# Tidying the fused attention kernel: a semaphore of the GPSIMD image preparation, weight operand names on the tensor engine, and the bank slice of the score exponentials

A Trainium2 kernel in raw Bass, reviewed for correctness before it was run.

## The reference

~~~python
import numpy as np
import jax
import jax.numpy as jnp
def _softmax(x, axis=-1):
    return jax.nn.softmax(x, axis=axis)
def _gelu(x):
    return jax.nn.gelu(x, approximate=True)
def _silu(x):
    return jax.nn.silu(x)
def _sigmoid(x):
    return jax.nn.sigmoid(x)
def _layernorm(x, axis=-1, eps=1e-5):
    m = jnp.mean(x, axis=axis, keepdims=True)
    v = jnp.var(x, axis=axis, keepdims=True)
    return (x - m) / jnp.sqrt(v + eps)
def _scatter_add(tgt, idx, src, axis=0):
    return tgt.at[idx].add(src)
def _segment_sum(src, seg, n):
    return jax.ops.segment_sum(src, seg, n)
kernel_name = 'mk_conv_seq_d1_conv_nhwc256_c97385'
def setup_inputs(seed: int = 0):
    np.random.seed(seed)
    _w = jnp.asarray
    def _rec_inputs():
        import jax
        import jax.numpy as jnp
        _gk = jax.random.key(seed)
        x = -0.0005207 + 1.001 * jax.random.normal(jax.random.fold_in(_gk, 1), (8, 32, 32, 256), jnp.float32)
        return x
    x = _rec_inputs()
    def _L0_conv_setup():
        import jax, jax.numpy as jnp
        import numpy as np
        N_CHANNELS = 256
        N_HEADS = 4
        key = jax.random.key(seed)
        k_x, k_qkv, k_out, k_b = jax.random.split(key, 4)
        C, h = (N_CHANNELS, N_HEADS)
        x = jax.random.normal(k_x, (8, 32, 32, C), dtype=jnp.float32)
        W_qkv = jax.random.normal(k_qkv, (C, h * C * 3), dtype=jnp.float32) * C ** (-0.5)
        W_out = jax.random.normal(k_out, (h * C, C), dtype=jnp.float32) * (h * C) ** (-0.5)
        b_out = jnp.zeros((C,), dtype=jnp.float32)
        return {'x': x, 'W_qkv': W_qkv, 'W_out': W_out, 'b_out': b_out}
    _L0_conv_all = _L0_conv_setup()
    _L0_conv_in = {k: v for k, v in _L0_conv_all.items() if k in ('W_qkv', 'W_out', 'b_out', )}
    del _L0_conv_all
    return {
        "x": x,
        "L0_conv_W_qkv": _L0_conv_in["W_qkv"],
        "L0_conv_W_out": _L0_conv_in["W_out"],
        "L0_conv_b_out": _L0_conv_in["b_out"],
    }
def reference(x, L0_conv_W_qkv, L0_conv_W_out, L0_conv_b_out):
    import jax
    import jax.numpy as jnp
    def _L0_conv_ref(x, W_qkv, W_out, b_out):
        import jax, jax.numpy as jnp
        import numpy as np
        N_CHANNELS = 256
        N_HEADS = 4
        B, H, W, C = x.shape
        h = W_qkv.shape[1] // (3 * C)
        scale = C ** (-0.5)
        xf = x.reshape(B, -1, C)
        qkv = jnp.einsum('bnc,cd->bnd', xf, W_qkv)
        qkv = qkv.reshape(B, -1, h, 3 * C)
        q, k, v = jnp.split(qkv, 3, axis=-1)
        atten = jnp.einsum('bihd,bjhd->bijh', q, k) * scale
        atten = jax.nn.softmax(atten, axis=2)
        res = jnp.einsum('bijh,bjhd->bihd', atten, v)
        res = res.reshape(B, -1, h * C)
        res = jnp.einsum('bnd,dc->bnc', res, W_out) + b_out
        res = res + xf
        return res.reshape(B, H, W, C)
    def _gn(v, G=32, eps=1e-5):
        B_, H_, W_, C_ = v.shape
        g = v.reshape(B_, H_, W_, G, C_ // G)
        m = jnp.mean(g, axis=(1, 2, 4), keepdims=True)
        s = jnp.var(g, axis=(1, 2, 4), keepdims=True)
        return ((g - m) / jnp.sqrt(s + eps)).reshape(v.shape)
    def _ln_c(v, eps=1e-6):
        m = jnp.mean(v, axis=-1, keepdims=True)
        s = jnp.var(v, axis=-1, keepdims=True)
        return (v - m) / jnp.sqrt(s + eps)
    def _ln_t(v, eps=1e-5):
        m = jnp.mean(v, axis=-1, keepdims=True)
        s = jnp.var(v, axis=-1, keepdims=True)
        return (v - m) / jnp.sqrt(s + eps)
    def _to_tokens(v):
        B_, H_, W_, C_ = v.shape
        return v.reshape(B_, H_ * W_, C_)
    def _from_tokens(t, like):
        return t.reshape(like.shape)
    x = _L0_conv_ref(x, L0_conv_W_qkv, L0_conv_W_out, L0_conv_b_out)
    return x
_drawn_inputs = setup_inputs
def setup_inputs(seed=0):
    import zlib
    import numpy as np
    out = dict(_drawn_inputs(seed))
    spreads = {'L0_conv_b_out': (0.0, 0.1)}
    factors = {}
    for name, (base, spread) in spreads.items():
        noise = np.random.default_rng([zlib.crc32(name.encode()), seed]).standard_normal(out[name].shape)
        drawn = base * np.exp(spread * noise) if base else spread * noise
        out[name] = jnp.asarray(drawn.astype(out[name].dtype))
    for name, factor in factors.items():
        out[name] = (out[name] * factor).astype(out[name].dtype)
    return out
~~~

## The kernel before

This version passed the check below.

~~~python
from contextlib import ExitStack
import concourse.bass as bass
from concourse import mybir
ALU = mybir.AluOpType
ACT = mybir.ActivationFunctionType
AX = mybir.AxisListType
F32 = mybir.dt.float32
F16 = mybir.dt.float16
U32 = mybir.dt.uint32
P = 128
BANK = 512
S_BANK = 0
Y_BANK = 4
MISC_BANK = 6
XT_BANK = 7
PREV_BANKS = (0, 1, 6, 7)
LAST_BANKS = (2, 3, 6, 7)
TOP = 2.0 ** 14
TINY = 2.0 ** -80
EXP_MASK = 0x7F800000
LN2 = 0.6931471805599453
PROB_SHIFT = 14 * LN2
def attention(nc, x, w_qkv, w_out, b_out, out):
    B, H, W, C = x.shape
    N = H * W
    HEADS = w_out.shape[0] // C
    CT = C // P
    JT = N // P
    PAIRS = B * HEADS
    GROUP = N // 2
    GT = GROUP // P
    QUARTER = N // HEADS
    QT_TILES = QUARTER // P
    assert C == 2 * P and HEADS == 4 and N == 2 * BANK and GT == 4 and QT_TILES == 2
    Q_DOWN = 1.0 / (4 * C * TOP)
    Y_DOWN = 1.0 / (N * TOP)
    SCORE = C ** -0.5 / (Q_DOWN * TOP ** 3)
    RESULT = 1.0 / (Y_DOWN * TOP ** 2)
    with ExitStack() as ctx:
        def sb(name, shape, dt):
            return ctx.enter_context(nc.sbuf_tensor(name, shape, dt))
        def sem(name):
            return ctx.enter_context(nc.semaphore(name))
        XSIZE = CT * N
        ASIZE = HEADS * CT * C
        TILE = 2 * N
        x_res = sb("x_res", [P, B * JT * C], F32)
        x_nat = sb("x_nat", [P, 4 * XSIZE], F16)
        x_turn = sb("x_turn", [P, 4, CT, N], F16)
        probs = sb("probs", [P, 2, N], F32)
        probs_t = sb("probs_t", [P, 2, 2, JT, GROUP], F16)
        q_t = sb("q_t", [P, 2, CT, N], F16)
        y_t = sb("y_t", [P, 2, CT, GROUP], F16)
        a_w = sb("a_w", [P, 2 * ASIZE], F16)
        m_w = sb("m_w", [P, 2 * ASIZE], F16)
        wqk = sb("wqk", [P, CT, HEADS, 2 * C], F32)
        wv = sb("wv", [P, CT, HEADS, C], F32)
        wo = sb("wo", [P, HEADS * CT, C], F32)
        wqk_flat = wqk[:].rearrange("p s h n -> p (s h n)")
        probs_n = wqk_flat.bitcast(F16)[:, 0:2 * TILE].rearrange("p (a i n) -> p a i n", a=2, i=2)
        m_raw = wqk_flat[:, TILE:TILE + ASIZE]
        bias = sb("bias", [P, C], F32)
        stage = sb("stage", [P, QT_TILES * C], F32)
        raw = sb("raw", [P, QT_TILES * C], F32)
        ident = sb("ident", [P, P], F32)
        ones = sb("ones", [P, P], F32)
        spread = sb("spread", [P, 4, P], F32)
        img_max = sb("img_max", [P, B], F32)
        head_max = sb("head_max", [P, HEADS], F32)
        cols = sb("cols", [P, 32], F32)
        x_scale = sb("x_scale", [P, B], F32)
        score_scale = sb("score_scale", [P, B], F32)
        neg_scale = sb("neg_scale", [P, B], F32)
        x_power = sb("x_power", [P, B], F32)
        res_scale = sb("res_scale", [P, B], F32)
        res_m = sb("res_m", [P, 1], F32)
        pool_scale = sb("pool_scale", [P, 1], F32)
        exp_scale = sb("exp_scale", [P, 2], F32)
        row_max = sb("row_max", [P, 2], F32)
        exp_bias = sb("exp_bias", [P, 2], F32)
        row_sum = sb("row_sum", [P, 2, GT], F32)
        row_inv = sb("row_inv", [P, 2, GT], F32)
        row_fac = sb("row_fac", [P, 2, GT], F32)
        ps = ctx.enter_context(nc.psum_tensor("ps", [P, 8, BANK], F32))
        pt32 = probs_t[:].rearrange("p a b j i -> p (a b j i)").bitcast(F32)
        w_turn = pt32[:, 0:3 * HEADS * CT * C].rearrange("p (m h s c) -> p m h s c", m=3, h=HEADS, s=CT)
        stage0 = pt32[:, 3 * HEADS * CT * C:3 * HEADS * CT * C + JT * C]
        def col(i):
            return cols[:, i:i + 1]
        A0, M0, XF0, XO0, TMP = 0, 4, 8, 12, 16
        A_SCALE, M_SCALE = A0 + 3, M0 + 3
        FIRST = 2
        w_in = [sem(f"w_in{h}") for h in range(HEADS)]
        wv_in = sem("wv_in")
        x_in = [sem(f"x_in{b}") for b in range(B)]
        wo_in, bias_in, stored = sem("wo_in"), sem("bias_in"), sem("stored")
        const_ready = sem("const_ready")
        w_kept_act, w_kept_dve = sem("w_kept_act"), sem("w_kept_dve")
        a_made, m_made = sem("a_made"), sem("m_made")
        a_high, a_split = sem("a_high"), sem("a_split")
        m_kept, m_high, m_split = sem("m_kept"), sem("m_high"), sem("m_split")
        m_scaled_ready = sem("m_scaled_ready")
        wv_turned, wv_kept = sem("wv_turned"), sem("wv_kept")
        spread_ready, spread_turned = sem("spread_ready"), sem("spread_turned")
        a_scale_ready, m_scale_ready = sem("a_scale_ready"), sem("m_scale_ready")
        res_ready = sem("res_ready")
        x_scale_ready = sem("x_scale_ready")
        pool_scale_ready = sem("pool_scale_ready")
        stage0_ready = sem("stage0_ready")
        dve_chain = sem("dve_chain")
        scores_made = sem("scores_made")
        y_made = sem("y_made")
        q_made = sem("q_made")
        out_made = sem("out_made")
        x_turned = sem("x_turned")
        probs_ready = sem("probs_ready")
        probs_high = sem("probs_high")
        y_high = sem("y_high")
        q_high = sem("q_high")
        xt_high = sem("xt_high")
        max_ready = sem("max_ready")
        exp_bias_ready = sem("exp_bias_ready")
        probs_split = sem("probs_split")
        y_split = sem("y_split")
        q_split = sem("q_split")
        xt_split = sem("xt_split")
        inv_ready = sem("inv_ready")
        fac_ready = sem("fac_ready")
        added = sem("added")
        probs_turned = [sem(f"probs_turned{i}") for i in range(2)]
        stage_ready = sem("stage_ready")
        raw_ready = sem("raw_ready")
        pool_chain = sem("pool_chain")
        xn_high = sem("xn_high")
        xn_split = sem("xn_split")
        turns_begun = sem("turns_begun")
        w_turned = sem("w_turned")
        x_dram = x.rearrange("b h w c -> (b h w) c").rearrange("(b t p) c -> b p t c", b=B, p=P)
        out_dram = out.rearrange("b h w c -> (b h w) c").rearrange("(g t p) c -> g p t c", g=2 * B, p=P)
        block = ctx.enter_context(nc.Block())
        @block.sync
        def _(sp):
            wsrc = w_qkv.rearrange("(s p) (h n) -> p s h n", p=P, h=HEADS)
            def load_image(b):
                dst = x_res[:, b * JT * C:(b + 1) * JT * C].rearrange("p (t c) -> p t c", c=C)
                sp.dma_start(dst, x_dram[b]).then_inc(x_in[b], 16)
            for h in range(HEADS):
                sp.dma_start(wqk[:, :, h, :], wsrc[:, :, h, 0:2 * C]).then_inc(w_in[h], 16)
                if h % 2:
                    load_image(h // 2)
            for s in range(CT):
                sp.dma_start(wv[:, s], wsrc[:, s, :, 2 * C:3 * C]).then_inc(wv_in, 16)
            sp.dma_start(wo[:], w_out.rearrange("(s p) c -> p s c", p=P)).then_inc(wo_in, 16)
            sp.dma_start(bias[:], b_out.rearrange("(a c) -> a c", a=1).broadcast_to([P, C])).then_inc(bias_in, 16)
            for b in range(FIRST, B):
                load_image(b)
            def turn_tile(k, half, t, later):
                f, parity = 2 * k + half, t % 2
                sp.wait_ge(probs_split, GT * f + t + 1)
                if t == 0 and later:
                    sp.wait_ge(y_made, 2 * (f - 2) + 2)
                sp.sem_inc(turns_begun, 1)
                dst = probs_t[:, half].rearrange("p i j q -> p (i j) q")[:, :, t * P:(t + 1) * P]
                src = probs_n[:, parity].rearrange("p i n -> p (i n)")
                sp.dma_start_transpose(dst, src).then_inc(probs_turned[parity], 16)
            def turn_pair(k, later):
                for half in range(2):
                    if half and not later:
                        sp.wait_ge(xn_split, HEADS)
                        sp.wait_ge(m_made, HEADS)
                    for t in range(GT):
                        turn_tile(k, half, t, later)
            def store(b, half):
                sp.wait_ge(added, 1 + GT * (2 * HEADS * b + 2 * HEADS - 1 + half))
                src = x_res[:, bass.ds((b * 2 + half) * GT * C, GT * C)].rearrange("p (t c) -> p t c", c=C)
                dst = out_dram[bass.ds(b * 2 + half, 1)].rearrange("g p t c -> p (g t) c")
                sp.dma_start(dst, src).then_inc(stored, 16)
            for h in range(HEADS):
                turn_pair(h, h > 0)
            with sp.Fori(1, B) as b:
                for h in range(HEADS):
                    turn_pair(HEADS * b + h, True)
                    if h == 1:
                        store(b - 1, 0)
                        store(b - 1, 1)
            store(B - 1, 0)
            store(B - 1, 1)
            sp.wait_ge(stored, 16 * 2 * B)
        @block.tensor
        def _(pe):
            def turn_weights(r, h, m):
                if r >= 4:
                    if r % 2 == 0:
                        pe.wait_ge(w_kept_act, (r - 4) // 2 + 1)
                    else:
                        pe.wait_ge(w_kept_dve, (r - 4) // 2 + 1)
                for s in range(CT):
                    for c in range(CT):
                        mm = pe.transpose(ps[:, 4 + r % 4, s * C + c * P:s * C + (c + 1) * P],
                                          wqk[:, c, h, m * C + s * P:m * C + (s + 1) * P], ident[:])
                mm.then_inc(w_turned, 1)
            def turn_v(h):
                if h == 0:
                    pe.wait_ge(wv_in, 16 * CT)
                    pe.wait_ge(q_split, CT)
                else:
                    pe.wait_ge(wv_kept, h)
                for s in range(CT):
                    for c in range(CT):
                        mm = pe.transpose(ps[:, XT_BANK, s * C + c * P:s * C + (c + 1) * P],
                                          wv[:, c, h, s * P:(s + 1) * P], ident[:])
                mm.then_inc(wv_turned, 1)
            def turn_column(i, bank):
                pe.wait_ge(spread_ready, i + 1)
                pe.transpose(ps[:, bank, 0:P], spread[:, i, :], ident[:]).then_inc(spread_turned, 1)
            def m_product(h):
                if h == 0:
                    pe.wait_ge(wo_in, 16)
                    pe.wait_ge(xt_split, HEADS)
                elif h >= 2:
                    pe.wait_ge(m_kept, h - 1)
                pe.wait_ge(wv_kept, h + 1)
                product(Y_BANK + h % 2, w_turn[:, 2, h], wo[:, h * CT:(h + 1) * CT, :], m_made)
            def product(bank, left, right, done):
                for c in range(CT):
                    for s in range(CT):
                        mm = pe.matmul(ps[:, bank, c * C:(c + 1) * C], left[:, s, c * P:(c + 1) * P],
                                       right[:, s, :], start=(s == 0), stop=(s == CT - 1))
                mm.then_inc(done, 1)
            pe.wait_ge(const_ready, 3)
            for h in range(HEADS + 1):
                if h < HEADS:
                    pe.wait_ge(w_in[h], 16)
                    turn_weights(2 * h, h, 0)
                    turn_weights(2 * h + 1, h, 1)
                if h >= 1:
                    pe.wait_ge(w_kept_act, h)
                    pe.wait_ge(w_kept_dve, h)
                    product(h - 1, w_turn[:, 0, h - 1], w_turn[:, 1, h - 1], a_made)
            turn_column(0, 4)
            turn_column(1, 5)
            pe.wait_ge(stage0_ready, 1)
            for q in range(HEADS):
                if q == 1:
                    pe.wait_ge(a_scale_ready, 1)
                for c in range(CT):
                    for j in range(QT_TILES):
                        o = (q * QT_TILES + j) * C + c * P
                        mm = pe.transpose(ps[:, 4 + q, c * QUARTER + j * P:c * QUARTER + (j + 1) * P],
                                          stage0[:, o:o + P], ident[:])
                mm.then_inc(x_turned, 1)
            a_flat, m_flat = a_w, m_w
            def parts():
                return ((0, 0), (0, 1), (1, 0))
            def q_bank(k_of, half, c2, bank=MISC_BANK):
                head = (k_of % HEADS) * (CT * C)
                par = ((k_of // HEADS) % 2) * 2
                first = True
                for c in range(CT):
                    for l, r in parts():
                        lhs = a_flat[:, bass.ds(head + (l * ASIZE + c * C + c2 * P), P)]
                        rhs = x_turn[:].rearrange("p a c n -> p (a c n)")[
                            :, bass.ds(par * (CT * N) + ((r * CT + c) * N + half * GROUP), GROUP)]
                        mm = pe.matmul(ps[:, bank, :], lhs, rhs, start=first,
                                       stop=(c == CT - 1 and (l, r) == (1, 0)))
                        first = False
                mm.then_inc(q_made, 1)
            def out_bank(k_of, pair):
                head = (k_of % HEADS) * (CT * C)
                for i in range(2):
                    q0 = (2 * pair + i) * P
                    first = True
                    for c in range(CT):
                        for l, r in parts():
                            mm = pe.matmul(ps[:, MISC_BANK, i * C:(i + 1) * C], y_t[:, l, c, q0:q0 + P],
                                           m_flat[:, bass.ds(head + (r * ASIZE + c * C), C)],
                                           start=first, stop=(c == CT - 1 and (l, r) == (1, 0)))
                            first = False
                mm.then_inc(out_made, 1)
            def last_out(q, bank, c):
                for l, r in parts():
                    o = r * ASIZE + ((HEADS - 1) * CT + c) * C
                    mm = pe.matmul(ps[:, bank, 0:C], y_t[:, l, c, q * P:(q + 1) * P], m_w[:, o:o + C],
                                   start=(c == 0 and (l, r) == (0, 0)),
                                   stop=(c == CT - 1 and (l, r) == (1, 0)))
                if c == CT - 1 and q % 2:
                    mm.then_inc(out_made, 1)
            def scores(k, half, t):
                par = ((k // HEADS) % 2) * 2
                q0 = half * GROUP + t * P
                for j in range(2):
                    first = True
                    for c in range(CT):
                        for l, r in parts():
                            rhs = x_turn[:].rearrange("p a c n -> p (a c n)")[
                                :, bass.ds(par * (CT * N) + ((r * CT + c) * N + j * BANK), BANK)]
                            mm = pe.matmul(ps[:, S_BANK + 2 * (t % 2) + j, :], q_t[:, l, c, q0:q0 + P], rhs,
                                           start=first, stop=(c == CT - 1 and (l, r) == (1, 0)))
                            first = False
                mm.then_inc(scores_made, 1)
            def weigh(k_of, par_group, t, c):
                img = ((k_of // HEADS) % 2) * (2 * XSIZE)
                for j in (2 * t, 2 * t + 1):
                    for l, r in parts():
                        lhs = x_nat[:, bass.ds(img + (l * XSIZE + j * C + c * P), P)]
                        mm = pe.matmul(ps[:, Y_BANK + c, :], lhs, probs_t[:, par_group, r, j, :],
                                       start=(j == 0 and (l, r) == (0, 0)),
                                       stop=(j == JT - 1 and (l, r) == (1, 0)))
                return mm
            pe.wait_ge(a_split, 1)
            for c2 in range(CT):
                pe.wait_ge(xt_split, 3 + c2)
                q_bank(0, 0, c2, MISC_BANK + c2)
            def phase(k, half, later, prep, last):
                f = 2 * k + half
                for t in range(GT):
                    n = GT * f + t
                    if not later and n < HEADS:
                        turn_v(n)
                    if not later and half and t == 3:
                        pe.wait_ge(q_split, 2 * f + 4)
                        turn_column(2, MISC_BANK)
                    if not later and n < 2:
                        pe.wait_ge(a_split, 2 * n + 2)
                    if t == 0:
                        pe.wait_ge(q_split, 2 * f + 2)
                        pe.wait_ge(xt_split, HEADS * (k // HEADS) + 4)
                    if later or half or t >= 2:
                        pe.wait_ge(probs_high, n - 1)
                    scores(k, half, t)
                    if t < 2 and not (last and half):
                        if t == 0 and later:
                            pe.wait_ge(added, 1 + GT * (f - 2))
                        if t == 0 and later and not half:
                            pe.wait_ge(m_scale_ready, 1)
                        if t == 1:
                            pe.wait_ge(q_split, 2 * f + 3)
                        if t == 0 and half:
                            pe.wait_ge(xt_split, HEADS * ((k + 1) // HEADS) + 2)
                        q_bank(k + half, 1 - half, t)
                    if t >= 2 and later:
                        if t == 2:
                            if last and half:
                                pe.wait_ge(added, 1 + GT * (f - 2))
                            else:
                                pe.wait_ge(q_split, 2 * f + 4)
                            pe.wait_ge(y_split, 2 * (f - 2) + 2)
                            pe.wait_ge(m_split, 1)
                        if t == 3:
                            pe.wait_ge(added, 1 + GT * (f - 2) + 2)
                        out_bank(k - 1, t - 2)
                    if not later and 1 <= n <= HEADS:
                        m_product(n - 1)
                    if prep and half and t == 2:
                        pe.wait_ge(stage_ready, k + 1)
                        pe.wait_ge(xt_split, k + HEADS)
                        if later:
                            pe.wait_ge(x_scale_ready, 2)
                        else:
                            pe.wait_ge(wv_kept, HEADS)
                        for c in range(CT):
                            for j in range(QT_TILES):
                                mm = pe.transpose(ps[:, XT_BANK, c * QUARTER + j * P:c * QUARTER + (j + 1) * P],
                                                  stage[:, j * C + c * P:j * C + (c + 1) * P], ident[:])
                        mm.then_inc(x_turned, 1)
                    if t == 0 and later:
                        for c in range(CT):
                            weigh(k - 1, half, GT - 1, c).then_inc(y_made, 1)
                    if t >= 1 and (later or half):
                        k_of = k if half else k - 1
                        if t == 1:
                            pe.wait_ge(probs_turned[0], 32 * f)
                            pe.wait_ge(probs_turned[1], 32 * f)
                            pe.wait_ge(xn_split, HEADS * (k_of // HEADS) + 4)
                        for c in range(CT):
                            if t == 1:
                                if later:
                                    pe.wait_ge(y_split, 2 * (f - 2) + c + 1)
                                else:
                                    pe.wait_ge(m_kept, HEADS - 1 + c)
                            weigh(k_of, 1 - half, t - 1, c)
                    if not later and half and t == 3:
                        pe.wait_ge(xt_split, HEADS + 1)
                        turn_column(3, XT_BANK)
            def pair(k, later, prep, last):
                phase(k, 0, later, prep, last)
                phase(k, 1, later, prep, last)
            pair(0, False, True, False)
            with pe.Fori(1, PAIRS - HEADS) as k:
                pair(k, True, True, False)
            with pe.Fori(PAIRS - HEADS, PAIRS - 1) as k:
                pair(k, True, False, False)
            pair(PAIRS - 1, True, False, True)
            f = 2 * PAIRS
            for c in range(CT):
                weigh(PAIRS - 1, 0, GT - 1, c).then_inc(y_made, 1)
            pe.wait_ge(probs_high, GT * f - 1)
            pe.wait_ge(added, 1 + GT * (f - 2))
            for c in range(CT):
                pe.wait_ge(y_split, 2 * (f - 2) + c + 1)
                for q in range(GT):
                    last_out(q, PREV_BANKS[q], c)
            pe.wait_ge(probs_turned[0], 32 * f)
            pe.wait_ge(probs_turned[1], 32 * f)
            pe.wait_ge(probs_high, GT * f)
            for c in range(CT):
                for t in range(GT):
                    mm = weigh(PAIRS - 1, 1, t, c)
                mm.then_inc(y_made, 1)
            pe.wait_ge(added, 1 + GT * (f - 1))
            for c in range(CT):
                pe.wait_ge(y_split, 2 * (f - 1) + c + 1)
                for q in range(GT):
                    last_out(q, LAST_BANKS[q], c)
        @block.scalar
        def _(act):
            def keep(r, h):
                act.wait_ge(w_turned, r + 1)
                act.activation(w_turn[:, 0, h].rearrange("p s c -> p (s c)"), ps[:, 4 + r % 4, :],
                               ACT.Copy).then_inc(w_kept_act, 1)
            for h in range(HEADS):
                keep(2 * h, h)
            act.wait_ge(a_scale_ready, 1)
            def a_part(h):
                act.activation(a_w[:, h * CT * C:(h + 1) * CT * C], ps[:, h, :], ACT.Copy,
                               scale=col(A_SCALE)).then_inc(a_high, 1)
            a_part(0)
            a_part(1)
            def xt_quarter(bank, par, q, done):
                act.wait_ge(x_turned, done)
                act.activation(x_turn[:, bass.ds(par, 1), :, bass.ds(q * QUARTER, QUARTER)].rearrange(
                    "p a c n -> p (a c) n"), ps[:, bank, :].rearrange("p (c n) -> p c n", c=CT),
                    ACT.Copy).then_inc(xt_high, 1)
            def q_part(half, c2, done, bank=MISC_BANK):
                act.wait_ge(q_made, done)
                act.activation(q_t[:, 0, c2, half * GROUP:(half + 1) * GROUP], ps[:, bank, :],
                               ACT.Copy, scale=Q_DOWN).then_inc(q_high, 1)
            def y_parts(g):
                for c in range(CT):
                    act.wait_ge(y_made, 2 * g + c + 1)
                    act.activation(y_t[:, 0, c, :], ps[:, Y_BANK + c, :], ACT.Copy,
                                   scale=Y_DOWN).then_inc(y_high, 1)
            for q in range(HEADS):
                xt_quarter(4 + q, 0, q, q + 1)
            for c2 in range(CT):
                q_part(0, c2, c2 + 1, MISC_BANK + c2)
                a_part(2 + c2)
            def phase(k, half, later, prep, last):
                f = 2 * k + half
                for t in range(GT):
                    n = GT * f + t
                    if not later and n < HEADS:
                        act.wait_ge(wv_turned, n + 1)
                        act.activation(w_turn[:, 2, n].rearrange("p s c -> p (s c)"), ps[:, XT_BANK, :],
                                       ACT.Copy).then_inc(wv_kept, 1)
                    if not later and 2 <= n <= HEADS + 1:
                        act.wait_ge(m_made, n - 1)
                        act.activation(m_raw[:, (n - 2) * CT * C:(n - 1) * CT * C], ps[:, Y_BANK + n % 2, :],
                                       ACT.Copy).then_inc(m_kept, 1)
                    if t == 1 and later:
                        y_parts(f - 2)
                    if t < 2 and not (last and half):
                        q_part(1 - half, t, 2 * f + 3 + t)
                    scores_of_tile = ps[:, S_BANK + 2 * (t % 2):S_BANK + 2 * (t % 2) + 2, :].rearrange("p a n -> p (a n)")
                    act.wait_ge(exp_bias_ready, n + 1)
                    act.activation(probs[:, t % 2, :], scores_of_tile, ACT.Exp, bias=exp_bias[:, t % 2:t % 2 + 1],
                                   scale=exp_scale[:, half:half + 1], accum_out=row_sum[:, half, t:t + 1]).then_inc(probs_ready, 1)
                    if later or half or t >= 2:
                        act.wait_ge(probs_turned[t % 2], 16 * (GT * k + 2 * half + t // 2))
                    act.activation(probs_n[:, t % 2, 0, :], scores_of_tile, ACT.Exp,
                                   bias=exp_bias[:, t % 2:t % 2 + 1],
                                   scale=exp_scale[:, half:half + 1]).then_inc(probs_high, 1)
                    if prep and half and t == 2:
                        xt_quarter(XT_BANK, (((k // HEADS) + 1) % 2) * 2, k % HEADS, k + HEADS + 1)
            def pair(k, later, prep, last):
                phase(k, 0, later, prep, last)
                phase(k, 1, later, prep, last)
            pair(0, False, True, False)
            act.wait_ge(m_scale_ready, 1)
            act.activation(m_w[:, 0:ASIZE], m_raw, ACT.Copy, scale=col(M_SCALE)).then_inc(m_high, 1)
            with act.Fori(1, PAIRS - HEADS) as k:
                pair(k, True, True, False)
            with act.Fori(PAIRS - HEADS, PAIRS - 1) as k:
                pair(k, True, False, False)
            pair(PAIRS - 1, True, False, True)
            f = 2 * PAIRS
            y_parts(f - 2)
            y_parts(f - 1)
        @block.vector
        def _(dve):
            chain = [0]
            def link(ins):
                chain[0] += 1
                ins.then_inc(dve_chain, 1)
                dve.wait_ge(dve_chain, chain[0])
            def keep(r, h):
                dve.wait_ge(w_turned, r + 1)
                dve.tensor_copy(w_turn[:, 1, h].rearrange("p s c -> p (s c)"),
                                ps[:, 4 + r % 4, :]).then_inc(w_kept_dve, 1)
            def spread_max(i, base):
                dve.tensor_scalar(spread[:, i, :], ones[:], col(base), None, ALU.mult).then_inc(spread_ready, 1)
            def scale(i, base, bank):
                dve.wait_ge(spread_turned, i + 1)
                link(dve.tensor_reduce(col(base), ps[:, bank, 0:P], AX.X, ALU.max))
                link(dve.tensor_scalar(col(base), col(base), TINY, None, ALU.max))
                link(dve.tensor_scalar(col(base + 1).bitcast(U32), col(base).bitcast(U32), EXP_MASK, None,
                                       ALU.bitwise_and))
                link(dve.reciprocal(col(base + 2), col(base + 1)))
                return dve.tensor_scalar(col(base + 3), col(base + 2), TOP, None, ALU.mult)
            def tables(base, first, end):
                def fill(table, value, times=None):
                    return dve.tensor_scalar(table[:, first:end], ones[:, first:end], value, times,
                                             ALU.mult, *(() if times is None else (ALU.mult,)))
                link(dve.tensor_scalar(col(TMP), col(base + 1), SCORE, col(A0 + 1), ALU.mult, ALU.mult))
                link(dve.tensor_scalar(col(TMP + 1), col(TMP), col(base + 1), None, ALU.mult))
                fill(score_scale, col(TMP + 1))
                fill(neg_scale, col(TMP + 1), -1.0)
                link(fill(x_power, col(base + 1)))
            def image_max(b):
                dve.wait_ge(x_in[b], 16)
                return dve.tensor_reduce(img_max[:, b:b + 1], x_res[:, b * JT * C:(b + 1) * JT * C], AX.X,
                                         ALU.max, apply_absolute_value=True)
            def a_max(h):
                dve.wait_ge(a_made, h + 1)
                return dve.tensor_reduce(head_max[:, h:h + 1], ps[:, h, :], AX.X, ALU.max,
                                         apply_absolute_value=True)
            def a_part(h):
                o = h * CT * C
                dve.wait_ge(a_high, h + 1)
                dve.scalar_tensor_tensor(out=a_w[:, ASIZE + o:ASIZE + o + CT * C], in0=ps[:, h, :],
                                         scalar=col(A_SCALE), in1=a_w[:, o:o + CT * C], op0=ALU.mult,
                                         op1=ALU.subtract).then_inc(a_split, 1)
            dve.wait_ge(const_ready, 3)
            for h in range(HEADS):
                keep(2 * h + 1, h)
                if h >= 1:
                    a_max(h - 1)
                if h == 1:
                    image_max(0)
            link(image_max(1))
            link(dve.tensor_reduce(col(XF0), img_max[:, 0:FIRST], AX.X, ALU.max))
            spread_max(0, XF0)
            link(a_max(HEADS - 1))
            link(dve.tensor_reduce(col(A0), head_max[:], AX.X, ALU.max))
            spread_max(1, A0)
            link(scale(0, XF0, 4))
            dve.tensor_scalar(stage0, x_res[:, 0:JT * C], col(XF0 + 3), None, ALU.mult).then_inc(stage0_ready, 1)
            scale(1, A0, 5).then_inc(a_scale_ready, 1)
            a_part(0)
            a_part(1)
            def xt_quarter(bank, par, q, done):
                dve.wait_ge(xt_high, done)
                def part(i):
                    return x_turn[:, bass.ds(par + i, 1), :, bass.ds(q * QUARTER, QUARTER)].rearrange(
                        "p a c n -> p (a c) n")
                dve.scalar_tensor_tensor(out=part(1), in0=ps[:, bank, :].rearrange("p (c n) -> p c n", c=CT),
                                         scalar=1.0, in1=part(0), op0=ALU.mult,
                                         op1=ALU.subtract).then_inc(xt_split, 1)
            def q_part(half, c2, done, bank=MISC_BANK):
                cut = slice(half * GROUP, (half + 1) * GROUP)
                dve.wait_ge(q_high, done)
                dve.scalar_tensor_tensor(out=q_t[:, 1, c2, cut], in0=ps[:, bank, :], scalar=Q_DOWN,
                                         in1=q_t[:, 0, c2, cut], op0=ALU.mult,
                                         op1=ALU.subtract).then_inc(q_split, 1)
            def y_parts(g):
                for c in range(CT):
                    dve.wait_ge(y_high, 2 * g + c + 1)
                    dve.scalar_tensor_tensor(out=y_t[:, 1, c, :], in0=ps[:, Y_BANK + c, :], scalar=Y_DOWN,
                                             in1=y_t[:, 0, c, :], op0=ALU.mult,
                                             op1=ALU.subtract).then_inc(y_split, 1)
            def probs_part(parity, n):
                dve.wait_ge(probs_high, n + 1)
                dve.tensor_tensor(probs_n[:, parity, 1, :], probs[:, parity, :], probs_n[:, parity, 0, :],
                                  ALU.subtract).then_inc(probs_split, 1)
            def row_factors(k_of, g, par):
                dve.wait_ge(probs_ready, GT * (g + 1))
                dve.reciprocal(row_inv[:, par, :], row_sum[:, par, :]).then_inc(inv_ready, 1)
                dve.wait_ge(inv_ready, g + 1)
                dve.tensor_scalar(row_fac[:, par, :], row_inv[:, par, :],
                                  res_scale[:, bass.ds(k_of // HEADS, 1)], None,
                                  ALU.mult).then_inc(fac_ready, 1)
            def add_out(k_of, g, half, pair_):
                dve.wait_ge(out_made, 2 * g + pair_ + 1)
                dve.wait_ge(fac_ready, g + 1)
                dve.wait_ge(added, 1 + GT * g)
                for i in range(2):
                    t = 2 * pair_ + i
                    dst = x_res[:, bass.ds((k_of // HEADS) * (JT * C) + (half * GT + t) * C, C)]
                    dve.scalar_tensor_tensor(out=dst, in0=ps[:, MISC_BANK, i * C:(i + 1) * C],
                                             scalar=row_fac[:, half, t:t + 1], in1=dst, op0=ALU.mult,
                                             op1=ALU.add).then_inc(added, 1)
            for q in range(HEADS):
                xt_quarter(4 + q, 0, q, q + 1)
            for c2 in range(CT):
                q_part(0, c2, c2 + 1, MISC_BANK + c2)
            a_part(2)
            a_part(3)
            tables(XF0, 0, FIRST)
            dve.tensor_copy(x_scale[:, 0:FIRST], col(XF0 + 3).to_broadcast([P, FIRST])).then_inc(x_scale_ready, 1)
            def extras(n):
                if n <= 4:
                    image_max(FIRST + n)
                elif n == 5:
                    dve.wait_ge(m_kept, HEADS)
                    link(dve.tensor_reduce(col(M0), m_raw, AX.X, ALU.max, apply_absolute_value=True))
                    spread_max(2, M0)
                elif n == 6:
                    link(image_max(B - 1))
                    link(dve.tensor_reduce(col(XO0), img_max[:, FIRST:B], AX.X, ALU.max))
                    spread_max(3, XO0)
                else:
                    link(scale(2, M0, MISC_BANK))
                    dve.tensor_scalar(res_m[:], col(M0 + 1), RESULT, None, ALU.mult).then_inc(m_scale_ready, 1)
                    dve.wait_ge(m_scale_ready, 1)
                    dve.tensor_scalar(res_scale[:, 0:FIRST], x_power[:, 0:FIRST], res_m[:], None,
                                      ALU.mult).then_inc(res_ready, 1)
                    dve.wait_ge(res_ready, 1)
                    row_factors(0, 0, 0)
            def finish_start():
                link(scale(3, XO0, XT_BANK))
                tables(XO0, FIRST, B)
                link(dve.tensor_copy(x_scale[:, FIRST:B], col(XO0 + 3).to_broadcast([P, B - FIRST])))
                dve.tensor_scalar(res_scale[:, FIRST:B], x_power[:, FIRST:B], res_m[:], None,
                                  ALU.mult).then_inc(x_scale_ready, 1)
            def phase(k, half, later, prep, last):
                f = 2 * k + half
                for t in range(GT):
                    n = GT * f + t
                    if t == 1 and later:
                        y_parts(f - 2)
                    if later or half or t:
                        probs_part((t + 1) % 2, n - 1)
                    dve.wait_ge(scores_made, n + 1)
                    dve.tensor_reduce(row_max[:, t % 2:t % 2 + 1],
                                      ps[:, S_BANK + 2 * (t % 2):S_BANK + 2 * (t % 2) + 2, :].rearrange(
                                          "p a n -> p (a n)"),
                                      AX.X, ALU.max).then_inc(max_ready, 1)
                    if t == 0:
                        dve.tensor_copy(exp_scale[:, half:half + 1], score_scale[:, bass.ds(k // HEADS, 1)])
                    dve.wait_ge(max_ready, n + 1)
                    dve.tensor_scalar(exp_bias[:, t % 2:t % 2 + 1], row_max[:, t % 2:t % 2 + 1],
                                      neg_scale[:, bass.ds(k // HEADS, 1)], PROB_SHIFT, ALU.mult, ALU.add).then_inc(exp_bias_ready, 1)
                    if t == 1 and later:
                        row_factors(k if half else k - 1, f - 1, 1 - half)
                    if t < 2 and not (last and half):
                        q_part(1 - half, t, 2 * f + 3 + t)
                    if t >= 2 and later:
                        add_out(k - 1, f - 2, half, t - 2)
                    if prep and half and t == 2:
                        xt_quarter(XT_BANK, (((k // HEADS) + 1) % 2) * 2, k % HEADS, k + HEADS + 1)
                    if not later:
                        extras(n)
            def pair(k, later, prep, last):
                phase(k, 0, later, prep, last)
                phase(k, 1, later, prep, last)
            pair(0, False, True, False)
            finish_start()
            with dve.Fori(1, PAIRS - HEADS) as k:
                pair(k, True, True, False)
            with dve.Fori(PAIRS - HEADS, PAIRS - 1) as k:
                pair(k, True, False, False)
            pair(PAIRS - 1, True, False, True)
            f = 2 * PAIRS
            probs_part(1, GT * f - 1)
            y_parts(f - 2)
            row_factors(PAIRS - 1, f - 1, 1)
            def last_add(g, half, q, bank):
                dve.wait_ge(out_made, 2 * g + q // 2 + 1)
                dve.wait_ge(fac_ready, g + 1)
                dve.wait_ge(added, 1 + GT * g)
                o = ((B - 1) * JT + half * GT + q) * C
                dve.scalar_tensor_tensor(out=x_res[:, o:o + C], in0=ps[:, bank, 0:C],
                                         scalar=row_fac[:, half, q:q + 1], in1=x_res[:, o:o + C], op0=ALU.mult,
                                         op1=ALU.add).then_inc(added, 1)
            for q in range(GT):
                last_add(f - 2, 0, q, PREV_BANKS[q])
            y_parts(f - 1)
            for q in range(GT):
                last_add(f - 1, 1, q, LAST_BANKS[q])
        @block.gpsimd
        def _(pool):
            pool.memset(ones[:], 1.0).then_inc(const_ready, 1)
            pool.memset(ident[:], 0.0).then_inc(const_ready, 1)
            pool.wait_ge(const_ready, 2)
            pool.affine_select(out=ident[:], in_=ident[:], compare_op=ALU.not_equal, fill=1.0, base=0,
                               pattern=[[-1, P]], channel_multiplier=1).then_inc(const_ready, 1)
            pool.wait_ge(stage0_ready, 1)
            for q in range(HEADS):
                cut = slice(q * QT_TILES * C, (q + 1) * QT_TILES * C)
                low = slice(XSIZE + cut.start, XSIZE + cut.stop)
                pool.tensor_copy(x_nat[:, cut], stage0[:, cut]).then_inc(xn_high, 1)
                pool.wait_ge(xn_high, q + 1)
                pool.tensor_tensor(x_nat[:, low], stage0[:, cut], x_nat[:, cut], ALU.subtract).then_inc(xn_split, 1)
            pool.wait_ge(bias_in, 16)
            img0 = x_res[:, 0:JT * C].rearrange("p (t c) -> p t c", c=C)
            pool.tensor_tensor(img0, img0, bias[:, None, :].to_broadcast([P, JT, C]), ALU.add).then_inc(added, 1)
            def prepare(k, later, scales):
                size = QT_TILES * C
                src = x_res[:, bass.ds((k + HEADS) * size, size)]
                o = (((k // HEADS) + 1) % 2) * (2 * XSIZE) + (k % HEADS) * size
                pool.wait_ge(x_scale_ready, scales)
                pool.tensor_copy(raw[:], src).then_inc(raw_ready, 1)
                pool.tensor_copy(pool_scale[:], x_scale[:, bass.ds((k // HEADS) + 1, 1)]).then_inc(
                    pool_scale_ready, 1)
                pool.wait_ge(x_turned, k + HEADS)
                pool.wait_ge(raw_ready, k + 1)
                pool.wait_ge(pool_scale_ready, k + 1)
                pool.tensor_tensor(stage[:], raw[:], pool_scale[:].to_broadcast([P, size]), ALU.mult).then_inc(stage_ready, 1)
                pool.wait_ge(bias_in, 16)
                pool.tensor_tensor(src.rearrange("p (t c) -> p t c", c=C), raw[:].rearrange("p (t c) -> p t c", c=C),
                                   bias[:, None, :].to_broadcast([P, QT_TILES, C]), ALU.add).then_inc(pool_chain, 1)
                pool.wait_ge(stage_ready, k + 1)
                if later:
                    pool.wait_ge(y_made, 4 * k)
                pool.tensor_copy(x_nat[:, bass.ds(o, size)], stage[:]).then_inc(xn_high, 1)
                pool.wait_ge(pool_chain, k + 1)
                pool.wait_ge(xn_high, k + HEADS + 1)
                pool.tensor_tensor(x_nat[:, bass.ds(o + XSIZE, size)], stage[:], x_nat[:, bass.ds(o, size)],
                                   ALU.subtract).then_inc(xn_split, 1)
                pool.wait_ge(xn_split, k + HEADS + 1)
            prepare(0, False, 1)
            m_scaled = wo[:].rearrange("p s c -> p (s c)")
            pool.wait_ge(m_made, HEADS)
            pool.wait_ge(m_scale_ready, 1)
            pool.tensor_tensor(m_scaled, m_raw, col(M_SCALE).to_broadcast([P, ASIZE]), ALU.mult).then_inc(m_scaled_ready, 1)
            pool.wait_ge(m_scaled_ready, 1)
            pool.wait_ge(m_high, 1)
            pool.tensor_tensor(m_w[:, ASIZE:2 * ASIZE], m_scaled, m_w[:, 0:ASIZE], ALU.subtract).then_inc(m_split, 1)
            with pool.Fori(1, HEADS) as k:
                prepare(k, True, 1)
            with pool.Fori(HEADS, PAIRS - HEADS) as k:
                prepare(k, True, 2)
_INS = ['x', 'L0_conv_W_qkv', 'L0_conv_W_out', 'L0_conv_b_out']
_OUTS = [((8, 32, 32, 256), 'float32')]
def kernel(**inputs):
    import numpy as _np
    import concourse.bacc as _bacc
    from concourse import mybir as _mybir
    from concourse.bass_utils import run_bass_kernel_spmd as _run
    nc = _bacc.Bacc("TRN2", target_bir_lowering=False, num_devices=1)
    arrays, args = {}, []
    for name in _INS:
        a = _np.ascontiguousarray(inputs[name])
        arrays[f"in_{name}_dram"] = a
        args.append(nc.dram_tensor(f"in_{name}_dram", a.shape, _mybir.dt.from_np(a.dtype), kind="ExternalInput").ap())
    for i, (shape, dtype) in enumerate(_OUTS):
        dt = _mybir.dt.from_np(_np.dtype(dtype))
        args.append(nc.dram_tensor(f"out_{i}_dram", shape, dt, kind="ExternalOutput").ap())
    attention(nc, *args)
    r = _run(nc, [arrays], core_ids=[0])
    got = tuple(r.results[0][f"out_{i}_dram"] for i in range(len(_OUTS)))
    return got[0]
~~~

## The change

The change makes a finished attention kernel easier to read without altering its schedule. The semaphore that the GPSIMD bias add raises gets a name that says what it means, `bias_given`. The aliases `a_flat` and `m_flat` go, so the products name `a_w` and `m_w` directly. The PSUM bank range of a score tile gets its own variable, and overlong calls are wrapped.

~~~diff
--- before.py
+++ after.py
@@ -129,9 +129,9 @@
         added = sem("added")
         probs_turned = [sem(f"probs_turned{i}") for i in range(2)]
         stage_ready = sem("stage_ready")
         raw_ready = sem("raw_ready")
-        pool_chain = sem("pool_chain")
+        bias_given = sem("bias_given")
         xn_high = sem("xn_high")
         xn_split = sem("xn_split")
         turns_begun = sem("turns_begun")
         w_turned = sem("w_turned")
@@ -248,18 +248,17 @@
                         o = (q * QT_TILES + j) * C + c * P
                         mm = pe.transpose(ps[:, 4 + q, c * QUARTER + j * P:c * QUARTER + (j + 1) * P],
                                           stage0[:, o:o + P], ident[:])
                 mm.then_inc(x_turned, 1)
-            a_flat, m_flat = a_w, m_w
             def parts():
                 return ((0, 0), (0, 1), (1, 0))
             def q_bank(k_of, half, c2, bank=MISC_BANK):
                 head = (k_of % HEADS) * (CT * C)
                 par = ((k_of // HEADS) % 2) * 2
                 first = True
                 for c in range(CT):
                     for l, r in parts():
-                        lhs = a_flat[:, bass.ds(head + (l * ASIZE + c * C + c2 * P), P)]
+                        lhs = a_w[:, bass.ds(head + (l * ASIZE + c * C + c2 * P), P)]
                         rhs = x_turn[:].rearrange("p a c n -> p (a c n)")[
                             :, bass.ds(par * (CT * N) + ((r * CT + c) * N + half * GROUP), GROUP)]
                         mm = pe.matmul(ps[:, bank, :], lhs, rhs, start=first,
                                        stop=(c == CT - 1 and (l, r) == (1, 0)))
@@ -272,9 +271,9 @@
                     first = True
                     for c in range(CT):
                         for l, r in parts():
                             mm = pe.matmul(ps[:, MISC_BANK, i * C:(i + 1) * C], y_t[:, l, c, q0:q0 + P],
-                                           m_flat[:, bass.ds(head + (r * ASIZE + c * C), C)],
+                                           m_w[:, bass.ds(head + (r * ASIZE + c * C), C)],
                                            start=first, stop=(c == CT - 1 and (l, r) == (1, 0)))
                             first = False
                 mm.then_inc(out_made, 1)
             def last_out(q, bank, c):
@@ -460,12 +459,14 @@
                     if t == 1 and later:
                         y_parts(f - 2)
                     if t < 2 and not (last and half):
                         q_part(1 - half, t, 2 * f + 3 + t)
-                    scores_of_tile = ps[:, S_BANK + 2 * (t % 2):S_BANK + 2 * (t % 2) + 2, :].rearrange("p a n -> p (a n)")
+                    banks = slice(S_BANK + 2 * (t % 2), S_BANK + 2 * (t % 2) + 2)
+                    scores_of_tile = ps[:, banks, :].rearrange("p a n -> p (a n)")
                     act.wait_ge(exp_bias_ready, n + 1)
                     act.activation(probs[:, t % 2, :], scores_of_tile, ACT.Exp, bias=exp_bias[:, t % 2:t % 2 + 1],
-                                   scale=exp_scale[:, half:half + 1], accum_out=row_sum[:, half, t:t + 1]).then_inc(probs_ready, 1)
+                                   scale=exp_scale[:, half:half + 1],
+                                   accum_out=row_sum[:, half, t:t + 1]).then_inc(probs_ready, 1)
                     if later or half or t >= 2:
                         act.wait_ge(probs_turned[t % 2], 16 * (GT * k + 2 * half + t // 2))
                     act.activation(probs_n[:, t % 2, 0, :], scores_of_tile, ACT.Exp,
                                    bias=exp_bias[:, t % 2:t % 2 + 1],
@@ -638,9 +639,10 @@
                     if t == 0:
                         dve.tensor_copy(exp_scale[:, half:half + 1], score_scale[:, bass.ds(k // HEADS, 1)])
                     dve.wait_ge(max_ready, n + 1)
                     dve.tensor_scalar(exp_bias[:, t % 2:t % 2 + 1], row_max[:, t % 2:t % 2 + 1],
-                                      neg_scale[:, bass.ds(k // HEADS, 1)], PROB_SHIFT, ALU.mult, ALU.add).then_inc(exp_bias_ready, 1)
+                                      neg_scale[:, bass.ds(k // HEADS, 1)], PROB_SHIFT, ALU.mult,
+                                      ALU.add).then_inc(exp_bias_ready, 1)
                     if t == 1 and later:
                         row_factors(k if half else k - 1, f - 1, 1 - half)
                     if t < 2 and not (last and half):
                         q_part(1 - half, t, 2 * f + 3 + t)
@@ -704,29 +706,32 @@
                     pool_scale_ready, 1)
                 pool.wait_ge(x_turned, k + HEADS)
                 pool.wait_ge(raw_ready, k + 1)
                 pool.wait_ge(pool_scale_ready, k + 1)
-                pool.tensor_tensor(stage[:], raw[:], pool_scale[:].to_broadcast([P, size]), ALU.mult).then_inc(stage_ready, 1)
+                pool.tensor_tensor(stage[:], raw[:], pool_scale[:].to_broadcast([P, size]),
+                                   ALU.mult).then_inc(stage_ready, 1)
                 pool.wait_ge(bias_in, 16)
                 pool.tensor_tensor(src.rearrange("p (t c) -> p t c", c=C), raw[:].rearrange("p (t c) -> p t c", c=C),
-                                   bias[:, None, :].to_broadcast([P, QT_TILES, C]), ALU.add).then_inc(pool_chain, 1)
+                                   bias[:, None, :].to_broadcast([P, QT_TILES, C]), ALU.add).then_inc(bias_given, 1)
                 pool.wait_ge(stage_ready, k + 1)
                 if later:
                     pool.wait_ge(y_made, 4 * k)
                 pool.tensor_copy(x_nat[:, bass.ds(o, size)], stage[:]).then_inc(xn_high, 1)
-                pool.wait_ge(pool_chain, k + 1)
+                pool.wait_ge(bias_given, k + 1)
                 pool.wait_ge(xn_high, k + HEADS + 1)
                 pool.tensor_tensor(x_nat[:, bass.ds(o + XSIZE, size)], stage[:], x_nat[:, bass.ds(o, size)],
                                    ALU.subtract).then_inc(xn_split, 1)
                 pool.wait_ge(xn_split, k + HEADS + 1)
             prepare(0, False, 1)
             m_scaled = wo[:].rearrange("p s c -> p (s c)")
             pool.wait_ge(m_made, HEADS)
             pool.wait_ge(m_scale_ready, 1)
-            pool.tensor_tensor(m_scaled, m_raw, col(M_SCALE).to_broadcast([P, ASIZE]), ALU.mult).then_inc(m_scaled_ready, 1)
+            pool.tensor_tensor(m_scaled, m_raw, col(M_SCALE).to_broadcast([P, ASIZE]),
+                               ALU.mult).then_inc(m_scaled_ready, 1)
             pool.wait_ge(m_scaled_ready, 1)
             pool.wait_ge(m_high, 1)
-            pool.tensor_tensor(m_w[:, ASIZE:2 * ASIZE], m_scaled, m_w[:, 0:ASIZE], ALU.subtract).then_inc(m_split, 1)
+            pool.tensor_tensor(m_w[:, ASIZE:2 * ASIZE], m_scaled, m_w[:, 0:ASIZE],
+                               ALU.subtract).then_inc(m_split, 1)
             with pool.Fori(1, HEADS) as k:
                 prepare(k, True, 1)
             with pool.Fori(HEADS, PAIRS - HEADS) as k:
                 prepare(k, True, 2)
~~~

## The check

The check is the build for the chip, then a run in the instruction-level simulator with its race detector on. The run must end, and the outputs must be finite and agree with the reference within bounds. The ways it can end:

A. it passes
B. a data race: two accesses to the same memory (SBUF, PSUM or DRAM) that nothing orders, a PSUM bank conflict among them
C. a semaphore race: a wait that different increments can meet, or an increment or clear that is not ordered with a wait and can change what the wait sees
D. deadlock or hang: instructions wait on each other for ever, whether the build finds the cycle, the simulator stops, or the run times out
E. NaN or inf turns up in an output or on the way
F. wrong values: finite, but they differ from the reference by more than the check allows
G. a read of memory that was never written or still holds another tile's data, or an access out of bounds
H. the build refuses the kernel: no space, an operand or instruction that the hardware rules do not allow, or a check of the builder such as low-precision accumulation
I. the chip stops the program with an error

## The review, before the run

Every hunk was checked for an effect on the emitted instruction streams. The constants are HEADS=4, B=8, PAIRS=32, CT=2, C=256, ASIZE=2048 and XSIZE=2048.

**Semaphore `bias_given`, the riskiest place.** All three uses of `pool_chain` (declaration, increment, wait) are renamed, and no other engine mentions the old name. The declaration stays in the same position, so the number and order of semaphores do not change.
- `prepare` runs once for k=0, in `Fori(1, HEADS)` for k=1..3 and in `Fori(HEADS, PAIRS - HEADS)` for k=4..27. That makes 28 increments of 1.
- The waits `pool.wait_ge(bias_given, k + 1)` ask for 1..28, one per trip, and each follows its own increment. No other instruction raises the semaphore, so a wait has only one way to be met.

**What that wait protects.**
- `raw` is read by the scaling and the bias add, then overwritten by the next trip's `pool.tensor_copy(raw[:], src)`. The waits on `stage_ready` and `bias_given` at k + 1 both precede the end of the trip. The Trainium skill's GPSIMD page says consecutive Pool instructions are no barrier between cores, so these waits should stay, and they do.
- The bias add writes `x_res`, to which VectorE later adds. The low-half subtraction that raises `xn_split` is issued after the `bias_given` wait.
- TensorE waits `xn_split, HEADS * (k_of // HEADS) + 4` before weighing, and VectorE's `add_out` waits on `out_made`. The chain from bias add to residual add is intact.

**Other counts in `prepare`.**
- `xn_high` starts with 4 increments and the wait is k + 5, which is exact. `xn_split` is the same.
- `x_turned` has 4 increments from `stage0`, then one per pair 0..27. The wait at k + 4 covers the transpose of the previous `stage`.
- `pool.wait_ge(y_made, 4 * k)` covers all weighing through pair k-1 before the other image's `x_nat` slot is rewritten. TensorE reaches that count at t=0 of phase (k, 1). It needs `stage_ready` k + 1 only at t=2, and `stage` is written before the `y_made` wait, so no cycle arises.

**Removed aliases.** `a_flat, m_flat = a_w, m_w` bound the same handles. Their only uses were in `q_bank` and `out_bank`, and both are replaced.
- The tensor block assigns neither `a_w` nor `m_w`, so the closure resolves them without an unbound local. `last_out` already used `m_w` this way.
- Largest end in `a_w`: 1536 + 2048 + 256 + 128 + 128 = 4096 = 2 * ASIZE.
- Largest end in `m_w`: 1536 + 2048 + 256 + 256 = 4096. Both are in bounds.

**`banks` in the scalar block.** `slice(S_BANK + 2 * (t % 2), S_BANK + 2 * (t % 2) + 2)` gives banks 0..1 or 2..3, as the inline index did.
- The name shadows nothing that is used: the helpers take `bank`, and `banks` is local to `phase`.
- It is rebuilt in each Python pass over `t`, and both `ACT.Exp` activations use the view at once. There is no late binding.
- TensorE's wait on `probs_high, n - 1` before reusing the two banks is untouched.

**Wrapped calls.**
- `accum_out=row_sum[:, half, t:t + 1]` keeps its place in the first exponential.
- `PROB_SHIFT, ALU.mult, ALU.add` keep their argument order.
- The `m_scaled` and `m_w` low-half operations keep their operands, order and increments. Every `then_inc` remains on the same instruction.

**Found safe in a line each.**
- SBUF and PSUM allocations: no shape, dtype or order changes.
- `wqk` aliases: `probs_n` takes fp32 words 0..2047 and `m_raw` takes 2048..4095, as before.
- Numerics: scales, shifts and fp16 splitting are the same.
- Matmul `start`/`stop` flags: unchanged.
- DMA and transposes: the sync block is not touched.
- Operand rules: no new instruction form appears.

The least trust belongs to the `bias_given` rename, since a missed use would give a name error or lose an ordering. All three uses are accounted for. The streams should match the version that passed.

Chances: A 97%, B 0.7%, C 0.4%, D 0.4%, E 0.1%, F 0.4%, G 0.2%, H 0.7%, I 0.1%.

Forecast: A.

## The result

The version passed the check.

## Which parts matter

Each of these was run through the same check:

- the change without its part at lines 464 to 642 (from `scores_of_tile = ps[:, S_BANK + 2 * (t % 2):S_BANK + 2 * (t % 2) + 2, `) of the kernel before: passed the check

## Why

The change holds because every hunk is a rename, the removal of an alias, a named slice or a line wrap. Operands, order of instructions, increments and wait values are those of the version that passed before.

**The GPSIMD semaphore.** The declaration `bias_given = sem("bias_given")` stands where `pool_chain` stood. The bias add raises it, and `pool.wait_ge(bias_given, k + 1)` waits on it.
- `prepare` runs for k=0, then k=1..3, then k=4..27: 28 increments against waits for 1 to 28. Each wait follows its own increment in the same trip, and nothing else raises the semaphore.
- The order from the bias add reaches beyond GPSIMD. The bias add writes a slice of `x_res` to which VectorE later adds in `add_out`. The low-half subtraction that raises `xn_split` comes after the bias add. TensorE waits for `HEADS * (k_of // HEADS) + 4` on `xn_split` before it weighs. From there `y_made`, `y_high`, `y_split` and `out_made` lead to VectorE's add.
- A slip in the rename could take, among others, three forms (none was run). One old name left in place is an undefined Python name, so the build stops. If both semaphores were declared, with the increment on one and the wait on the other, the first wait for 1 would never be met. In code order that waiter, in `prepare(0, False, 1)`, stands after the bias add, and no later instruction could release it. A dropped wait would leave no wait on the bias add itself before the subtraction that raises `xn_split`; whether the race detector would report that is not shown.

**The aliases.** `a_flat, m_flat = a_w, m_w` bound the same handles. The only uses were in `q_bank` and `out_bank`, and both now name the tensors. Nothing in the tensor block assigns `a_w` or `m_w`, so neither name becomes an unbound local. The largest slices end at 1536 + 2048 + 256 + 128 + 128 = 4096 for `a_w` and 1536 + 2048 + 256 + 256 = 4096 for `m_w`. Both tensors are 2 * 2048 columns wide. A use left behind would have been an undefined name at build time (not run).

**The score banks.** `banks = slice(S_BANK + 2 * (t % 2), S_BANK + 2 * (t % 2) + 2)` gives banks 0 and 1 for even `t`, and 2 and 3 for odd `t`. It is built inside the loop over `t` and used at once.
- TensorE waits `probs_high, n - 1` before it writes tile n. It may therefore write tile n+1, into the other two banks, while ScalarE still reads tile n.
- Had the slice lost `t % 2`, an odd tile's exponentials would read banks 0 and 1, where TensorE may be writing the next tile (not run).

**The wrapped calls.** `accum_out=row_sum[:, half, t:t + 1]` stays on the first exponential. `PROB_SHIFT, ALU.mult, ALU.add` keep their places. Each `then_inc` stays on its instruction.

**What the runs settle.** The whole change passes. It also passes without its part at lines 464 to 642, so neither the `banks` slice nor the wraps in that range are needed for the pass. The rename and the alias removal were not run on their own. That they emit the same instructions follows from reading the diff; no instruction listing is shown.

## On a chip

No run on a chip is shown. A simulator pass leaves open whether the chip's `Exp`, which the Trainium skill's page "ScalarE: Activation LUTs" measures as off by up to 165 ULP for inputs in [1, 2), keeps the outputs within the bounds; whether the simulator models that error is not shown. The change itself adds no new question for the chip, which rests on the code.

## The review in hindsight

The forecast was right. The step that decided it was accounting for every use of each changed name: "All three uses of `pool_chain` (declaration, increment, wait) are renamed", then 28 increments against waits for 1 to 28, then the two uses of the aliases. It also asked the Python questions that such edits raise: unbound locals, shadowing and late binding.

One argument is looser than it looks. The review cites the GPSIMD page to say that the waits protecting `raw` should stay. That page's hazard concerns partitions that a different core wrote. `raw` is written and read over the same 128 partitions by every instruction, so each core meets only its own 16. The page does not say that a wait between such accesses can be left out. The forecast does not depend on this argument.

## What to carry to other kernels

In a change that only renames and reflows, list every use of each old name and confirm that all were replaced, then check that each `then_inc` and each positional operand stayed where it was. For a renamed semaphore, count its increments and waits over all loop trips and trace which later accesses on other engines rely on that wait. For an expression moved into a variable inside a loop over tiles, check that it still depends on the loop index.
